# A change to a kernel

A Trainium2 kernel in raw Bass. Each change is traced through the code before it is run; then its result is given, and at the end why.

## The inputs

From the reference program:

~~~python
kernel_name = 'mk_xattn_ffn_d2_seqx_r8_df4a0a'
~~~

The reference program's inputs, by name, type and shape:

~~~text
x: float32 [64, 64, 128]
ctx_768: float32 [64, 64, 96]
mask_BxS_bf1: bool [64, 64]
mask_BxS2_bf1: bool [64, 64]
L0_xattn_Wq: float32 [128, 128]
L0_xattn_Wk: float32 [96, 128]
L0_xattn_Wv: float32 [96, 128]
L0_xattn_W_film_in: float32 [128, 256]
L0_xattn_b_film_in: float32 [256]
L0_xattn_W_film_out: float32 [128, 256]
L0_xattn_b_film_out: float32 [256]
L0_xattn_g_norm_in: float32 [128]
L0_xattn_b_norm_in: float32 [128]
L0_xattn_g_norm_out: float32 [128]
L0_xattn_b_norm_out: float32 [128]
L0_xattn_g_ffn: float32 [128]
L0_xattn_b_ffn: float32 [128]
L0_xattn_W1: float32 [128, 512]
L0_xattn_b1: float32 [512]
L0_xattn_W2: float32 [512, 128]
L0_xattn_b2: float32 [128]
L0_xattn_log_dt: float32 [128]
L0_xattn_A_re: float32 [128, 64]
L0_xattn_A_im: float32 [128, 64]
L0_xattn_C_re: float32 [128, 64]
L0_xattn_C_im: float32 [128, 64]
L0_xattn_D_skip: float32 [128]
L0_xattn_mod_gate: float32 []
L0_ffn_rw1: float32 [128, 512]
L0_ffn_rb1: float32 [512]
L0_ffn_rw2: float32 [512, 8]
L0_ffn_rb2: float32 [8]
L0_ffn_ew1: float32 [8, 128, 512]
L0_ffn_eb1: float32 [8, 512]
L0_ffn_ew2: float32 [8, 512, 128]
L0_ffn_eb2: float32 [8, 128]
L1_xattn_Wq: float32 [128, 128]
L1_xattn_bq: float32 [128]
L1_xattn_Wk: float32 [96, 128]
L1_xattn_bk: float32 [128]
L1_xattn_Wv: float32 [96, 128]
L1_xattn_bv: float32 [128]
L1_xattn_Wo: float32 [128, 128]
L1_xattn_bo: float32 [128]
L1_xattn_scale: float32 [1]
L1_ffn_Wg: float32 [8, 128]
L1_ffn_W1: float32 [8, 256, 128]
L1_ffn_b1: float32 [8, 256]
L1_ffn_A1: float32 [8, 16, 128]
L1_ffn_B1: float32 [8, 256, 16]
L1_ffn_W2: float32 [8, 128, 256]
L1_ffn_b2: float32 [8, 128]
L1_ffn_A2: float32 [8, 16, 256]
L1_ffn_B2: float32 [8, 128, 16]
L1_ffn_W3: float32 [8, 256, 128]
L1_ffn_b3: float32 [8, 256]
L1_ffn_A3: float32 [8, 16, 128]
L1_ffn_B3: float32 [8, 256, 16]
~~~

## The kernel

This version passes the check below. Parts that the changes do not touch are left out, as marked.

~~~python
from contextlib import ExitStack
import numpy as np
import concourse.bass as bass
from concourse import mybir
F32 = mybir.dt.float32
U8 = mybir.dt.uint8
I32 = mybir.dt.int32
U32 = mybir.dt.uint32
F32R = mybir.dt.float32r
ALU = mybir.AluOpType
ACT = mybir.ActivationFunctionType
AX = mybir.AxisListType
P = 128
B, T, D = 64, 64, 128
DC = 96
NT = B * T // P
TB = 4
NBLK = NT // TB
# ... lines 19 to 22 left out
HID = 512
NE = 8
CAP = 512
# ... lines 26 to 39 left out
class Steps:
    def __init__(self, eng, sem):
        self.eng, self.sem, self.n = eng, sem, 0
    def did(self, ins):
        ins.then_inc(self.sem, 1)
        self.n += 1
    def wait(self):
        self.eng.wait_ge(self.sem, self.n)
    def then(self, ins):
        self.did(ins)
        self.wait()
# ... lines 51 to 58 left out
class Marks:
    def __init__(self, eng, sem):
        self.eng, self.sem, self.n = eng, sem, 0
    def did(self, ins):
        ins.then_inc(self.sem, 1)
        self.n += 1
        return self.n
    def wait(self, n):
        self.eng.wait_ge(self.sem, n)
class Chip:
    def __init__(self, nc, ctx):
        self.nc, self.ctx = nc, ctx
        self.own, self.before = [], []
    def sb(self, name, shape, dt=F32, ctx=None):
        return (ctx or self.ctx).enter_context(self.nc.sbuf_tensor(name, shape, dt))
    def ps(self, name, shape, ctx, dt=F32):
        return ctx.enter_context(self.nc.psum_tensor(name, shape, dt))
    def sem(self, name):
        self.own.append(self.nc.alloc_semaphore(name=name))
        return self.own[-1]
# ... lines 79 to 83 left out
        self.own, self.before = [], self.own
# ... lines 85 to 103 left out
def after(eng, sem, n):
    if not isinstance(n, int) or n > 0:
        eng.wait_ge(sem, n)
def wide(ap, shape):
    return ap.to_broadcast(shape)
# ... lines 109 to 124 left out
class Fold:
    NC = HE // P
    DEPTH = 3
    def __init__(self, C, A, G, ctx):
        self.A, self.G = A, G
        NC = self.NC
        def sb(name, shape, n):
            return [C.sb(f"fold_{name}{j}", shape, ctx=ctx) for j in range(n)]
# ... lines 133 to 136 left out
        self.pst = C.ps("fold_pst", [P, 4, P], ctx)
# ... lines 138 to 145 left out
    def sync(self, sp):
        A, NC = self.A, self.NC
        def part(dst, src):
# ... lines 149 to 164 left out
        j, A = e % self.DEPTH, self.A
# ... lines 166 to 177 left out
    def product(self, pe, e):
        b, j, NC, ident = e % self.DEPTH, e % 2, self.NC, self.G.ident
# ... lines 180 to 203 left out
        G = self.G
# ... lines 205 to 208 left out
def setup(nc, C, A, G):
    with ExitStack() as ctx:
# ... lines 211 to 227 left out
        w2 = {"mv": C.sb("w_mv2", [P, NT, 2], ctx=ctx), "v": C.sb("w_v2", [P, NT], ctx=ctx), "a": w["a"], "rstd": G.rstd2, "half": G.half}
        w["half"] = G.half
        psv = C.ps("psv", [P, 512], ctx)
        pst = psv[:, 256:512]
# ... lines 232 to 238 left out
        with nc.Block() as block:
            @block.sync
            def _(sp):
# ... lines 242 to 252 left out
                for b2 in range(2):
                    src = bass.AP(m.tensor, b2 * T, [[0, T], [2 * T, NT], [1, T]])
                    sp.dma_start(mk8[T * b2:T * b2 + T, :, :], src).then_inc(s["masks"], 16)
                sp.dma_start(tm8[:], A["mask_BxS_bf1"].rearrange("(n b) t -> n (b t)", b=2)).then_inc(s["masks"], 16)
                loads = [(G.gin[:], A["L0_xattn_g_norm_in"].partition_broadcast(P)),
# ... lines 258 to 267 left out
            def _(pool):
# ... lines 269 to 282 left out
                step = Steps(pool, s["step"])
# ... lines 284 to 297 left out
                row = G.filmw[DC:DC + 1, :]
# ... lines 299 to 326 left out
            def _(act):
# ... lines 328 to 331 left out
                for name, (at, n) in VEC.items():
                    src = A[name]
                    if len(src.shape) == 1:
                        src = src.rearrange("(c p) -> c p", p=D)
                    else:
                        src = src.rearrange("e (c p) -> (e c) p", p=D)
# ... lines 338 to 368 left out
            def _(dve):
# ... lines 370 to 378 left out
                TT, TS = dve.tensor_tensor, dve.tensor_scalar
# ... lines 380 to 450 left out
def first_attention(nc, C, A, G):
    scale = 1.0 / float(np.sqrt(DH0).astype(np.float32))
    with ExitStack() as ctx:
# ... lines 454 to 456 left out
        xf, cf = two("xf", [D, P]), two("cf", [DC, P])
# ... lines 458 to 462 left out
        xn = C.sb("xn", [P, D], ctx=ctx)
# ... lines 464 to 474 left out
        with nc.Block() as block:
            @block.sync
            def _(sp):
                def rows(t):
# ... lines 479 to 565 left out
            def _(act):
                act.preload_act_table(ACT.Exp)
                copy = lambda out, in_: act.activation(out, in_, ACT.Copy)
                def slot(x):
# ... lines 570 to 582 left out
                    if qk.real():
# ... lines 584 to 587 left out
                        for h in range(H0):
                            rows = slice(DH0 * h, DH0 * h + DH0)
# ... lines 590 to 603 left out
            def _(dve):
# ... lines 605 to 625 left out
                def slot(x):
# ... lines 627 to 637 left out
                    if p.real():
                        own.wait(masked)
                        summed = own.did(dve.tensor_reduce(rs[p.j][:, 0, :], pr[p.j][:], AX.X, ALU.add))
# ... lines 641 to 659 left out
def toeplitz(G, sp, row, done):
    src = bass.AP(G.kd.tensor, T - row, [[0, 2], [P, D], [1, T]])
    whole = G.toe[:]
    pitch = whole.ap[0][0]
    dst = bass.AP(whole.tensor, whole.offset + row * pitch, [[T * pitch, 2], [T, D], [1, T]])
    sp.dma_start(dst, src).then_inc(done, 16)
def convolution(nc, C, A, G):
    CH = 16
    NG = D // CH
    with ExitStack() as ctx:
# ... lines 670 to 679 stand in the diff
                    pool.tensor_tensor(G.XT[:, :, ch], G.XT[:, :, ch], yn[g % 2][:], ALU.add).then_inc(s["y_sum"], 1)
                    pool.wait_ge(s["y_sum"], g + 1)
            @block.tensor
            def _(pe):
                for g in range(NG):
                    after(pe, s["y_film"], g - 3)
                    for c in range(CH):
                        for b2 in range(2):
                            rows = slice(T * b2, T * b2 + T)
                            mm = pe.matmul(psy[g % 4][rows, c, :], G.toe[rows, g * CH + c, :], G.XM[rows, :, g * CH + c],
                                           start=True, stop=True)
                    mm.then_inc(s["y"], 1)
            @block.vector
            def _(dve):
                for g in range(NG + 1):
                    if g < NG:
                        dve.wait_ge(s["y"], g + 1)
                        after(dve, s["y_shift"], g - 1)
                        dve.tensor_tensor(ym[g % 2][:], psy[g % 4][:].rearrange("p c b -> p b c"),
                                          G.FO[:, :, g * CH:g * CH + CH], ALU.mult).then_inc(s["y_film"], 1)
                    if g > 0:
                        q = g - 1
                        dve.wait_ge(s["y_film"], q + 1)
                        after(dve, s["y_sum"], q - 1)
                        dve.tensor_tensor(yn[q % 2][:], ym[q % 2][:], G.FO[:, :, D + q * CH:D + q * CH + CH],
                                          ALU.add).then_inc(s["y_shift"], 1)
def combine_rows(nc, C, G):
    with ExitStack() as ctx:
        ya = C.sb("comb_y", [P, 2, NT, D], ctx=ctx)
        xs = [C.sb(f"comb_xs{j}", [P, TB, D], ctx=ctx) for j in range(2)]
# ... lines 710 to 716 stand in the diff
            return slice(b * TB, (b + 1) * TB)
        with nc.Block() as block:
            @block.sync
            def _(sp):
                for b in range(NBLK):
                    for k in range(2):
                        sp.dma_start(ya[:, k, tiles(b), :], planes[:, k, tiles(b), :]).then_inc(fetched[b], 16)
            @block.gpsimd
            def _(pool):
# ... lines 726 to 732 stand in the diff
                        after(pool, s["xs"], b - 2)
                        inverse_root(pool, step, ln[(b - 1) % 2], s["root"])
            @block.vector
            def _(dve):
                step = Steps(dve, s["dve"])
                for b in range(NBLK + 1):
                    if b < NBLK:
                        x = G.X[:, tiles(b), :]
                        dve.wait_ge(s["pair"], b + 1)
                        dve.tensor_tensor(x, x, ya[:, 0, tiles(b), :], ALU.add).then_inc(s["sum"], 1)
                        dve.wait_ge(s["sum"], b + 1)
                        after(dve, s["xs"], b - 1)
                        block_statistics(dve, step, x, ln[b % 2]).then_inc(s["var"], 1)
                    if b > 0:
                        q = b - 1
                        dve.wait_ge(s["root"], q + 1)
                        after(dve, s["turned"], q - 1)
                        normalise_block(dve, xs[q % 2], G.X[:, tiles(q), :], ln[q % 2]).then_inc(s["xs"], 1)
            @block.tensor
            def _(pe):
                for b in range(NBLK):
                    pe.wait_ge(s["xs"], b + 1)
                    after(pe, s["turned_sb"], b - 1)
                    for k in range(TB):
                        mm = pe.transpose(pst[b % 2][:, k * P:(k + 1) * P], xs[b % 2][:, k, :], G.ident[:])
# ... lines 758 to 766 stand in the diff
        full = {n: C.sb(tag + n, [P, NT] + k, ctx=ctx) for n, k in (("st", [6]), ("mv", [2]), ("v", []), ("rstd", []))}
        def part(b, n=1):
            return {k: m[:, b * TB:(b + n) * TB] for k, m in full.items()} | {"half": G.half}
        HALF = NBLK // 2
        pst = [C.ps(f"{tag}pst{j}", [P, TB * P], ctx) for j in range(2)]
        s = {n: C.sem(tag + n) for n in ("var", "root", "xs", "turned", "turned_sb", "dve", "pool")}
        with nc.Block() as block:
            @block.gpsimd
            def _(pool):
                step = Steps(pool, s["pool"])
                for half in range(2):
                    pool.wait_ge(s["var"], (half + 1) * HALF)
                    inverse_root(pool, step, part(half * HALF, HALF), s["root"])
            @block.vector
            def _(dve):
                step = Steps(dve, s["dve"])
                for b in range(NBLK):
                    block_statistics(dve, step, G.X[:, b * TB:(b + 1) * TB, :], part(b)).then_inc(s["var"], 1)
                for b in range(NBLK):
                    dve.wait_ge(s["root"], b // HALF + 1)
                    after(dve, s["turned"], b - 1)
                    normalise_block(dve, xs[b % 2], G.X[:, b * TB:(b + 1) * TB, :], part(b)).then_inc(s["xs"], 1)
            @block.tensor
            def _(pe):
                for b in range(NBLK):
                    pe.wait_ge(s["xs"], b + 1)
                    after(pe, s["turned_sb"], b - 1)
                    for k in range(TB):
                        mm = pe.transpose(pst[b % 2][:, k * P:(k + 1) * P], xs[b % 2][:, k, :], G.ident[:])
                    mm.then_inc(s["turned"], 1)
            @block.scalar
            def _(act):
                act.preload_act_table(ACT.Copy)
                for b in range(NBLK):
                    act.wait_ge(s["turned"], b + 1)
                    act.activation(G.XF[:, b * TB * P:(b + 1) * TB * P], pst[b % 2][:], ACT.Copy).then_inc(s["turned_sb"], 1)
# ... lines 803 to 819 left out
def gate(dve, step, w):
# ... lines 821 to 823 left out
    step.then(dve.tensor_tensor(w["gate"], a[:], wide(w["p"][:, 0, :].unsqueeze(2), full), ALU.mult))
    step.then(dve.tensor_tensor(w["gate"], w["gate"], w["e"][:], ALU.add))
def routing_memory(C, ctx, tag, G):
    w = {"m": C.sb(tag + "m", [P, 2, NT], ctx=ctx), "e": C.sb(tag + "e", [P, NT, NE], ctx=ctx),
         "idx": C.sb(tag + "idx", [P, NT], ctx=ctx), "d": C.sb(tag + "d", [P, NT], ctx=ctx),
         "oh": [C.sb(tag + f"oh{k}", [P, NT, NE], ctx=ctx) for k in range(2)],
         "p": C.sb(tag + "p", [P, 2, NT], ctx=ctx), "gate": G.gate[:]}
    return w
def first_mlp_and_router(nc, C, A, G):
    gv, bv = VEC["L0_xattn_g_ffn"][0], VEC["L0_xattn_b_ffn"][0]
    b1, rb1 = VEC["L0_xattn_b1"][0], VEC["L0_ffn_rb1"][0]
    NH = HID // P
# ... lines 836 to 844 stand in the diff
        hs, rs = two("mlp_hs", [P, NH, TB * P]), two("rt_rs", [P, NH, TB * P])
        nb = C.sb("mlp_nb", [P, TB, D], ctx=ctx)
        st = [{n: C.sb(f"mlp_ln{q}_{n}", sh, ctx=ctx) for n, sh in (("st", [P, TB, 6]), ("mv", [P, TB, 2]), ("v", [P, TB]),
               ("a", [P, TB]), ("rstd", [P, TB]))} | {"half": G.half} for q in range(3)]
        lg = C.sb("rt_lg", [P, NT, NE], ctx=ctx)
# ... lines 850 to 852 left out
        NS2, NI = NE * CAP // P, 2 * NT
        count_i, count = (C.sb("rt_count" + n, [P, P], dt=k, ctx=ctx) for n, k in (("_i", I32), ("", F32)))
        name_i, name = (C.sb("rt_name" + n, [P, NI], dt=k, ctx=ctx) for n, k in (("_i", I32), ("", F32)))
        spare_i, spare = (C.sb("rt_spare" + n, [P, NS2], dt=k, ctx=ctx) for n, k in (("_i", I32), ("", F32)))
        slot, high, low = (C.sb("rt_" + n, [P, NI], ctx=ctx) for n in ("slot", "high", "low"))
# ... lines 858 to 876 stand in the diff
            return 0 <= t < NBLK
# ... lines 878 to 891 stand in the diff
                    q = NI * D // 4
                    sp.dma_start(cleared[:, k * q:(k + 1) * q], zeros[:]).then_inc(s["cleared"], 16)
                rows = G.rows.rearrange("(p t) d -> p t d", p=P)
                for b in range(NBLK):
                    sp.wait_ge(s["xn"], b + 1)
                    sp.dma_start(rows[:, b * TB:(b + 1) * TB, :], G.XT[:, b * TB:(b + 1) * TB, :]).then_inc(s["rows"], 16)
                sp.wait_ge(s["cleared"], 4 * 16)
# ... lines 899 to 915 stand in the diff
                            pool.wait_ge(var[q], b + 1)
                            inverse_root(pool, step, st[q], root[q])
                    if blk(t + 2):
                        rows = slice((t + 2) * TB, (t + 3) * TB)
# ... lines 920 to 934 stand in the diff
                        pe.wait_ge(s["xs"], t + 2)
                        after(pe, s["xf"], t + 1)
                        after(pe, s["xf1"], t - 2)
                        for k in range(TB):
                            mm = pe.transpose(pst[:, k * P:(k + 1) * P], xs[j][:, k, :], G.ident[:])
                        mm.then_inc(s["turned"], 1)
                    if blk(t):
                        pe.wait_ge(s["xf"], t + 1)
                        for c in range(NH):
                            after(pe, r_sb[c], t - 2)
                            pe.matmul(psh[c][:], w1[:, c * P:(c + 1) * P], xf[t % 2][:], start=True, stop=True).then_inc(h_ps[c], 1)
# ... lines 946 to 960 left out
                    if blk(t):
                        after(pe, s["y_taken"], t - 1)
                        for c in range(NH):
                            pe.wait_ge(h_sb[c], t + 1)
                            for k in range(TB):
                                mm = pe.matmul(psy[t % 2][:, k, :], hs[t % 2][:, c, k * P:(k + 1) * P], w2[:, c, :],
                                               start=(c == 0 and k == 0), stop=(c == NH - 1), skip_group_check=True)
                        mm.then_inc(s["y"], 1)
                    if blk(t - 2):
                        b = t - 2
                        pe.wait_ge(s["xf1"], b + 1)
                        for c in range(NH):
                            after(pe, h_sb[c], min(t + 1, NBLK))
                            pe.matmul(psh[c][:], rw1[:, c * P:(c + 1) * P], xf1[b % 2][:], start=True, stop=True).then_inc(r_ps[c], 1)
# ... lines 975 to 981 stand in the diff
                pe.matmul(psl[:, 1, :, :], G.ones[:], run[1][:], start=False, stop=True).then_inc(s["pos"], 1)
                pe.wait_ge(s["named"], 1)
# ... lines 984 to 991 stand in the diff
                for t in range(-1, NBLK + 3):
                    if blk(t + 1):
                        act.wait_ge(s["turned"], t + 2)
                        act.activation(xf[(t + 1) % 2][:], pst[:], ACT.Identity, scale=G.vec[:, gv:gv + 1],
                                       bias=G.vec[:, bv:bv + 1]).then_inc(s["xf"], 1)
                    if blk(t):
                        for c in range(NH):
                            act.wait_ge(h_ps[c], t + 1)
                            act.activation(hs[t % 2][:, c, :], psh[c][:], ACT.Gelu, bias=G.vec[:, b1 + c:b1 + c + 1]).then_inc(h_sb[c], 1)
                    if blk(t - 3):
                        b = t - 3
                        act.wait_ge(s["logits"], b + 1)
                        act.activation(lgt[:, b * TB:(b + 1) * TB, :].rearrange("p k t -> p (k t)"), psg[:], ACT.Copy).then_inc(s["logits_sb"], 1)
                    if blk(t - 2):
                        b = t - 2
                        act.wait_ge(s["turned1"], b + 1)
                        act.activation(xf1[b % 2][:], pst[:], ACT.Identity).then_inc(s["xf1"], 1)
                        for c in range(NH):
                            act.wait_ge(r_ps[c], b + 1)
# ... lines 1011 to 1020 stand in the diff
                        x, xt = (m[:, last * TB:(last + 1) * TB, :] for m in (G.X, G.XT))
                        dve.wait_ge(root[2], last + 1)
                        normalise_block(dve, xt, x, st[2]).then_inc(s["xn"], 1)
                    if blk(t + 2):
                        b = t + 2
                        x = G.XT[:, b * TB:(b + 1) * TB, :]
                        after(dve, s["xs"], b)
                        block_statistics(dve, step, x, st[0]).then_inc(var[0], 1)
                    if blk(close):
                        xt = G.XT[:, close * TB:(close + 1) * TB, :]
                        dve.wait_ge(s["y"], close + 1)
                        dve.wait_ge(s["biased"], close + 1)
                        dve.tensor_tensor(xt, xt, psy[close % 2][:], ALU.add).then_inc(s["y_taken"], 1)
                        dve.wait_ge(s["y_taken"], close + 1)
# ... lines 1035 to 1052 left out
                dve.wait_ge(s["summed"], 1)
                step.then(dve.tensor_tensor(lg[:], psl[:, 0, :, :], wide(rb2[:].unsqueeze(1), [P, NT, NE]), ALU.add))
                two_largest(dve, step, C, G, lg[:], w, G.iota8)
                dve.sem_inc(s["d"], 1)
# ... lines 1057 to 1059 left out
                src, k = 0, 1
                while k < NT:
                    dve.tensor_copy(run[1 - src][:, 0:k, :], run[src][:, 0:k, :])
                    step.then(dve.tensor_tensor(run[1 - src][:, k:NT, :], run[src][:, k:NT, :], run[src][:, 0:NT - k, :], ALU.add))
                    src, k = 1 - src, 2 * k
                assert src == 1
# ... lines 1066 to 1072 stand in the diff
                step.then(TT(sel[:], psl[:, 1, :, :], wide(base[:].unsqueeze(1), [P, NT, NE]), ALU.add))
                step.then(TT(sel[:], sel[:], w["e"][:], ALU.mult))
                for k in range(2):
                    step.then(TT(lg[:], w["oh"][k][:], sel[:], ALU.mult))
                    step.then(dve.tensor_reduce(slot[:, k * NT:(k + 1) * NT], lg[:], AX.X, ALU.add))
                step.then(TS(high[:], slot[:], 1.0 / P, -64.5 / P, ALU.mult, ALU.add))
                step.then(TS(high[:], high[:], ROUND, None, ALU.add))
                step.then(TS(high[:], high[:], ROUND, None, ALU.subtract))
                step.did(dve.scalar_tensor_tensor(low[:], high[:], -float(P), slot[:], ALU.mult, ALU.add))
                TT(column[:], wide(count[:, 0:NS2].unsqueeze(1), [P, NI, NS2]), wide(high[:].unsqueeze(2), [P, NI, NS2]),
# ... lines 1083 to 1097 stand in the diff
                step.then(TT(home[:], home[:], names, ALU.add))
                step.did(dve.tensor_copy(G.source[:], source[:]))
                step.then(dve.tensor_copy(G.home[:], home[:]))
def prepare_biases(C, A, tag, name, ctx):
# ... lines 1102 to 1113 left out
def add_gated_biases(nc, C, G, tag, memory):
    with ExitStack() as ctx:
        gs, bd = memory
        gt = C.sb(tag + "gt", [P, NBLK, P], ctx=ctx)
        pst = [C.ps(f"{tag}pst{j}", [P, NBLK // 2, P], ctx) for j in range(2)]
        psy = [C.ps(f"{tag}psy{j}", [P, TB, D], ctx) for j in range(6)]
        s = {n: C.sem(tag + n) for n in ("gs", "turned", "turned_sb", "y", "x")}
        with nc.Block() as block:
            @block.tensor
            def _(pe):
                pe.wait_ge(s["gs"], 1)
                for half in range(2):
                    for k in range(NBLK // 2):
                        b = half * (NBLK // 2) + k
                        mm = pe.transpose(pst[half][:, k, :], gs[:, b, :, :].rearrange("p k e -> p (k e)"), G.ident[:])
                    mm.then_inc(s["turned"], 1)
                for b in range(NBLK):
                    pe.wait_ge(s["turned_sb"], b // (NBLK // 2) + 1)
                    after(pe, s["x"], b - len(psy) + 1)
                    pe.matmul(psy[b % len(psy)][:], gt[:, b, :], bd[:], start=True, stop=True).then_inc(s["y"], 1)
            @block.scalar
            def _(act):
                for half in range(2):
                    act.wait_ge(s["turned"], half + 1)
                    act.activation(gt[:, half * NBLK // 2:(half + 1) * NBLK // 2, :], pst[half][:], ACT.Copy).then_inc(s["turned_sb"], 1)
            @block.vector
            def _(dve):
                dve.tensor_copy(gs[:, :, :, 0:NE], G.gate[:].rearrange("p (b k) e -> p b k e", k=TB)).then_inc(s["gs"], 1)
                for b in range(NBLK):
                    dve.wait_ge(s["y"], b + 1)
                    rows = G.X[:, b * TB:(b + 1) * TB, :]
                    dve.tensor_tensor(rows, rows, psy[b % len(psy)][:], ALU.add).then_inc(s["x"], 1)
def first_experts(nc, C, A, G):
    eb1 = VEC["L0_ffn_eb1"][0]
    S = CAP // P
# ... lines 1149 to 1155 stand in the diff
        b2 = C.sb("ex_b2", [1, NE, D], ctx=ctx)
        psh = [C.ps(f"ex_psh{c}", [P, CAP], ctx) for c in range(4)]
        pst = C.ps("ex_pst", [P, CAP], ctx)
        psy = [C.ps(f"ex_psy{j}", [P, S, D], ctx) for j in range(2)]
        s = {n: C.sem("ex_" + n) for n in ("turned", "turned_sb", "y", "y_sb", "b2")}
# ... lines 1161 to 1167 stand in the diff
            def _(sp):
                for e in range(NE):
                    j = e % 2
                    if e >= 2:
                        sp.wait_ge(s["y"], e - 1)
                    sp.dma_start(w1[j][:], A["L0_ffn_ew1"][e]).then_inc(loaded[j], 16)
                    sp.dma_start(w2[j][:], A["L0_ffn_ew2"][e].rearrange("(c p) d -> p c d", p=P)).then_inc(loaded[j], 16)
                    if e == 0:
                        sp.dma_start(b2[:], A["L0_ffn_eb2"].rearrange("(a e) d -> a e d", a=1)).then_inc(s["b2"], 16)
# ... lines 1177 to 1206 stand in the diff
                    j = e % 2
                    pe.wait_ge(loaded[j], (e // 2 + 1) * 32)
                    pe.wait_ge(s["turned_sb"], e + 1)
                    for c in range(4):
                        after(pe, h_sb[c], e)
                        pe.matmul(psh[c][:], w1[j][:, c * P:(c + 1) * P], xt[j][:], start=True, stop=True).then_inc(h_ps[c], 1)
                    if e + 1 < NE:
                        turn(e + 1)
                    after(pe, s["y_sb"], e - 1)
                    pe.wait_ge(s["b2"], 16)
                    pe.matmul(psy[j][:], G.onesrow[:], wide(b2[:, e:e + 1, :], [1, S, D]), start=True, stop=False, skip_group_check=True)
# ... lines 1218 to 1224 left out
            def _(act):
                act.preload_act_table(ACT.Relu)
                for e in range(NE):
                    after(act, s["y"], e - 1)
                    for c in range(4):
                        act.wait_ge(h_ps[c], e + 1)
                        v = eb1 + 4 * e + c
                        act.activation(hs[e % 2][:, c, :], psh[c][:], ACT.Relu, bias=G.vec[:, v:v + 1]).then_inc(h_sb[c], 1)
            @block.vector
            def _(dve):
                def keep_rows(e):
# ... lines 1236 to 1245 stand in the diff
                    if e > 0:
                        keep_rows(e - 1)
                keep_rows(NE - 1)
def second_attention(nc, C, A, G):
# ... lines 1250 to 1252 left out
    with ExitStack() as ctx:
# ... lines 1254 to 1278 left out
        with nc.Block() as block:
            @block.sync
            def _(sp):
                for dst, name in ((wq, "Wq"), (wk, "Wk"), (wv, "Wv"), (wo, "Wo")):
                    sp.dma_start(dst[:], A["L1_xattn_" + name]).then_inc(s["weights"], 16)
                sp.dma_start(bo[:], A["L1_xattn_bo"].partition_broadcast(P)).then_inc(s["weights"], 16)
                sp.dma_start(sca[:], A["L1_xattn_scale"].partition_broadcast(P)).then_inc(s["weights"], 16)
            @block.gpsimd
            def _(pool):
                step = Steps(pool, s["pool"])
                step.then(pool.memset(m4[:], 1.0))
                for g in range(4):
                    rows = m4[32 * g:32 * g + 32, :]
# ... lines 1292 to 1300 left out
                def slot(x):
# ... lines 1302 to 1317 left out
                    if x.real():
                        if x.t == 0:
                            pool.wait_ge(s["const"], 1)
                        row = G.X[:, x.t, :]
# ... lines 1322 to 1325 left out
            def _(pe):
                pe.wait_ge(s["weights"], 96)
                pe.matmul(pso[:, 384:512], wide(G.vec[:, bvi:bvi + 1], [P, P]), wo[:], start=True, stop=True).then_inc(s["const_ps"], 1)
                def slot(x):
                    a, g, c, d = x.by(3), x.by(1), x.by(-1), x.by(-2)
                    if g.real():
# ... lines 1332 to 1334 left out
                        for half in range(2):
                            for b in range(2):
                                for h in range(2):
                                    rows = slice(64 * half + 32 * h, 64 * half + 32 * h + 32)
# ... lines 1339 to 1389 left out
            def _(act):
# ... lines 1391 to 1393 left out
                ident = ACT.Identity
# ... lines 1395 to 1428 left out
            def _(dve):
# ... lines 1430 to 1435 left out
                def slot(x):
# ... lines 1437 to 1463 left out
                    if d.real():
                        row = G.X[:, d.t, :]
# ... lines 1466 to 1473 left out
def second_router(nc, C, A, G, clear, load):
    with ExitStack() as ctx:
# ... lines 1476 to 1480 left out
        psl = C.ps("g1_psl", [P, NT, NE], ctx)
# ... lines 1482 to 1484 left out
            def _(sp):
                sp.dma_start(wg[:], A["L1_ffn_Wg"]).then_inc(s["wg"], 16)
                load(sp)
            @block.gpsimd
            def _(pool):
                clear(pool)
            @block.tensor
            def _(pe):
                pe.wait_ge(s["wg"], 16)
                pe.transpose(psw[:], wg[:], G.ident[0:NE, 0:NE]).then_inc(s["wg_ps"], 1)
                pe.wait_ge(s["wg_sb"], 1)
                for t in range(NT):
                    mm = pe.matmul(psl[:, t, :], G.XF[:, t * P:(t + 1) * P], wgt[:], start=True, stop=True)
                mm.then_inc(s["logits"], 1)
            @block.scalar
            def _(act):
                act.preload_act_table(ACT.Exp)
                act.wait_ge(s["wg_ps"], 1)
                act.activation(wgt[:], psw[:], ACT.Copy).then_inc(s["wg_sb"], 1)
                act.wait_ge(s["d"], 1)
                act.activation(w["d"][:], w["d"][:], ACT.Exp).then_inc(s["exp"], 1)
            @block.vector
            def _(dve):
                step = Steps(dve, s["dve"])
                dve.wait_ge(s["logits"], 1)
                step.then(dve.tensor_copy(lg[:], psl[:]))
                two_largest(dve, step, C, G, lg[:], w, G.iota8)
                dve.sem_inc(s["d"], 1)
                dve.wait_ge(s["exp"], 1)
                weigh(dve, step, w)
                gate(dve, step, w)
def second_experts(nc, C, A, G):
    b1i, b3i = VEC["L1_ffn_b1"][0], VEC["L1_ffn_b3"][0]
    NC = HE // P
    with ExitStack() as ctx:
# ... lines 1520 to 1525 left out
        psh = [[C.ps(f"e1_ps{m}{c}", [P, TB * P], ctx) for c in range(NC)] for m in (1, 3)]
        psy = [C.ps(f"e1_psy{j}", [P, TB, D], ctx) for j in range(2)]
# ... lines 1528 to 1531 left out
        with nc.Block() as block:
# ... lines 1533 to 1544 left out
            def _(sp):
                ov = G.out.rearrange("(n b) t d -> (b t) n d", b=2)
                for b in range(NBLK):
                    rows = slice(b * TB, (b + 1) * TB)
                    sp.wait_ge(s["y_sum"], (NE - 1) * NBLK + b + 1)
                    sp.dma_start(ov[:, rows, :], G.X[:, rows, :]).then_inc(s["stored"], 16)
                sp.wait_ge(s["stored"], NBLK * 16)
# ... lines 1552 to 1581 left out
            def _(act):
                act.preload_act_table(ACT.Silu)
                def slot(e, b, n, j):
                    for c in range(NC):
                        k = b1i + NC * e + c
                        act.wait_ge(h_ps[0][c], n + 1)
                        act.activation(sg[j][:, c, :], psh[0][c][:], ACT.Silu, bias=G.vec[:, k:k + 1]).then_inc(silu[c], 1)
                experts(act, slot)
            @block.gpsimd
            def _(pool):
                for b in range(NBLK):
                    t = slice(b * TB * P, (b + 1) * TB * P)
                    pool.wait_ge(s["x_high"], b + 1)
                    pool.tensor_tensor(XL[:, t], G.XF[:, t], XH[:, t].bitcast(F32), ALU.subtract).then_inc(s["x_low"], 1)
                for e in range(NE):
                    pool.wait_ge(s["w_high"], e + 1)
                    pool.tensor_tensor(wl[e % 2][:], G.w13[:, e, :, :, :], wh[e % 2][:].bitcast(F32), ALU.subtract).then_inc(s["w_low"], 1)
            @block.vector
            def _(dve):
                def cut(e):
                    dve.tensor_copy(wh[e % 2][:], G.w13[:, e, :, :, :]).then_inc(s["w_high"], 1)
                def take(e, b, n, j):
# ... lines 1604 to 1606 left out
                    for k in range(TB):
                        row = G.X[:, bass.ds(b * TB + k, 1), :].rearrange("p a d -> p (a d)")
# ... lines 1609 to 1630 left out
def program(nc, A, out, last=99):
    with ExitStack() as ctx:
        C, G = Chip(nc, ctx), Globals()
        G.kd = nc.dram_tensor("s4d_kernel", (D, P), F32, kind="Internal").ap()
        G.rows = nc.dram_tensor("rows", (B * T, D), F32, kind="Internal").ap()
        G.planes = nc.dram_tensor("planes", (1 + 2 * B * T + NE * CAP, D), F32, kind="Internal").ap()
        G.out = out
        G.X = C.sb("X", [P, NT, D])
        G.XT = C.sb("XT", [P, NT, D])
        G.ctxT = C.sb("ctxT", [DC, B * T])
        G.ident = C.sb("ident", [P, P])
        G.triu = C.sb("triu", [P, P])
        G.ones = C.sb("ones", [P, P])
        G.onesrow = C.sb("onesrow", [1, P])
        G.iota8 = C.sb("iota8", [P, NE])
        G.vec = C.sb("vec", [P, NVEC])
        G.tmask = C.sb("tmask", [P, NT])
        G.mg = C.sb("mg", [P, 1])
        G.dt = C.sb("dt", [P, 1])
        G.rstd2 = C.sb("rstd2", [P, NT])
# ... lines 1651 to 1656 stand in the diff
            G.pen = C.sb("pen", [P, NT, T], ctx=early)
            G.gin = C.sb("gin", [P, D], ctx=early)
            G.bin = C.sb("bin", [P, D], ctx=early)
# ... lines 1660 to 1670 left out
                convolution(nc, C, A, G)
                C.end_phase()
        with ExitStack() as late:
# ... lines 1674 to 1680 stand in the diff
            if last >= 6:
                first_experts(nc, C, A, G)
                C.end_phase()
# ... lines 1684 to 1714 left out
~~~

## The check

Each version is built for the chip and then run in the instruction-level simulator with its race detector on. The run must end, and the outputs must be finite and agree with the reference within bounds. A version can fail by a data race, a semaphore race, a deadlock, NaN or inf, wrong values, a read of memory that it has not written, or a refusal by the build. The simulator fills memory that was never written with NaN and refuses most reads of bytes that still belong to an earlier tile.

## Change 1, to the kernel above

~~~diff
--- before.py
+++ after.py
@@ -670,10 +670,24 @@
         psy = [C.ps(f"psy{j}", [P, CH, NT], ctx) for j in range(4)]
         ym = [C.sb(f"ym{j}", [P, NT, CH], ctx=ctx) for j in range(2)]
         yn = [C.sb(f"yn{j}", [P, NT, CH], ctx=ctx) for j in range(2)]
-        s = {n: C.sem("conv_" + n) for n in ("y", "y_film", "y_shift", "y_sum")}
+        s = {n: C.sem("conv_" + n) for n in ("y", "y_film", "y_shift", "y_sum", "padded", "weights")}
         with nc.Block() as block:
+            @block.sync
+            def _(sp):
+                sp.wait_ge(s["padded"], 1)
+                m = G.mlp
+                loads = ((m["w1"][:], A["L0_xattn_W1"]), (m["w2"][:], A["L0_xattn_W2"].rearrange("(c p) d -> p c d", p=P)),
+                         (m["b2"][:], A["L0_xattn_b2"].partition_broadcast(P)),
+                         (m["gout"][:], A["L0_xattn_g_norm_out"].partition_broadcast(P)),
+                         (m["bout"][:], A["L0_xattn_b_norm_out"].partition_broadcast(P)),
+                         (m["rw1"][:], A["L0_ffn_rw1"]), (m["rw2"][:, :, 0:NE], A["L0_ffn_rw2"].rearrange("(c p) e -> p c e", p=P)),
+                         (m["rb2"][:], A["L0_ffn_rb2"].partition_broadcast(P)))
+                for dst, src in loads:
+                    sp.dma_start(dst, src).then_inc(s["weights"], 16)
+                sp.wait_ge(s["weights"], 16 * len(loads))
             @block.gpsimd
             def _(pool):
+                pool.memset(G.mlp["rw2"][:], 0.0).then_inc(s["padded"], 1)
                 for g in range(NG):
                     ch = slice(g * CH, g * CH + CH)
                     pool.wait_ge(s["y_shift"], g + 1)
@@ -710,7 +724,7 @@
         ln = [{n: C.sb(f"comb_{n}{j}", [P, TB] + k, ctx=ctx) for n, k in (("st", [6]), ("mv", [2]), ("v", []), ("rstd", []))} | {"half": G.half}
               for j in range(2)]
         pst = [C.ps(f"comb_pst{j}", [P, TB * P], ctx) for j in range(2)]
-        s = {n: C.sem("comb_" + n) for n in ("pair", "sum", "var", "root", "xs", "turned", "turned_sb", "dve", "pool")}
+        s = {n: C.sem("comb_" + n) for n in ("scaled", "pair", "sum", "var", "root", "xs", "turned", "turned_sb", "dve", "pool")}
         fetched = [C.sem(f"comb_fetched{b}") for b in range(NBLK)]
         planes = G.planes[1:1 + 2 * B * T, :].rearrange("(k p t) d -> p k t d", k=2, p=P)
         def tiles(b):
@@ -726,7 +740,7 @@
                 step = Steps(pool, s["pool"])
                 for b in range(NBLK + 1):
                     if b < NBLK:
-                        pool.wait_ge(fetched[b], 2 * 16)
+                        pool.wait_ge(s["scaled"], b + 1)
                         pool.tensor_tensor(ya[:, 0, tiles(b), :], ya[:, 0, tiles(b), :], ya[:, 1, tiles(b), :], ALU.add).then_inc(s["pair"], 1)
                     if b > 0:
                         pool.wait_ge(s["var"], b)
@@ -758,9 +772,17 @@
                     mm.then_inc(s["turned"], 1)
             @block.scalar
             def _(act):
-                for b in range(NBLK):
-                    act.wait_ge(s["turned"], b + 1)
-                    act.activation(G.XF[:, b * TB * P:(b + 1) * TB * P], pst[b % 2][:], ACT.Copy).then_inc(s["turned_sb"], 1)
+                for b in range(NBLK + 2):
+                    if b < NBLK:
+                        act.wait_ge(fetched[b], 2 * 16)
+                        for k in range(2):
+                            for t in range(b * TB, (b + 1) * TB):
+                                m = act.activation(ya[:, k, t, :], ya[:, k, t, :], ACT.Copy, scale=G.prob[:, k, t:t + 1])
+                        m.then_inc(s["scaled"], 1)
+                    if b >= 2:
+                        q = b - 2
+                        act.wait_ge(s["turned"], q + 1)
+                        act.activation(G.XF[:, q * TB * P:(q + 1) * TB * P], pst[q % 2][:], ACT.Copy).then_inc(s["turned_sb"], 1)
 def turn_rows(nc, C, G, tag):
     with ExitStack() as ctx:
         xs = [C.sb(f"{tag}xs{j}", [P, TB, D], ctx=ctx) for j in range(2)]
@@ -836,9 +858,8 @@
     with ExitStack() as ctx:
         def two(name, shape):
             return [C.sb(f"{name}{j}", shape, ctx=ctx) for j in range(2)]
-        w1, rw1 = C.sb("w1", [D, HID], ctx=ctx), C.sb("rw1", [D, HID], ctx=ctx)
-        w2, rw2 = C.sb("w2", [P, NH, D], ctx=ctx), C.sb("rw2", [P, NH, 32], ctx=ctx)
-        pick = C.sb("rt_pick", [P, NE], ctx=ctx)
+        w1, rw1, w2, rw2, b2, gout, bout, rb2 = (G.mlp[n] for n in ("w1", "rw1", "w2", "rw2", "b2", "gout", "bout", "rb2"))
+        pick = C.sb("rt_pick", [P, 32], ctx=ctx)
         lgt = G.XF[:].rearrange("p (n t) -> p n t", t=P)
         b2, gout, bout, rb2 = (C.sb(n, [P, k], ctx=ctx) for n, k in (("b2", D), ("gout", D), ("bout", D), ("rb2", NE)))
         xs, xf, xf1 = two("mlp_xs", [P, TB, D]), two("mlp_xf", [D, TB * P]), two("rt_xf", [D, TB * P])
@@ -858,19 +879,20 @@
         column = C.sb("rt_column", [P, NI, NS2], ctx=ctx)
         second, vacant, source, home = (C.sb("rt_" + n, [P, NS2], ctx=ctx) for n in ("second", "vacant", "source", "home"))
         zeros = C.sb("rt_zeros", [P, NI * D // 4], ctx=ctx)
-        w = routing_memory(C, ctx, "rt_", G)
-        given = G.XF[:].rearrange("p (i q s) -> p i q s", q=2, s=NS2)
+        w = routing_memory(C, ctx, "rt_", G) | {"p": G.prob}
+        given = G.XF[:].rearrange("p (q i s) -> p q i s", q=2, s=NS2)[:, 0]
+        part = C.sb("rt_part", [P, P], ctx=ctx)
         row = [m[:].rearrange("p c n -> p (c n)").rearrange("p (i r) -> p i r", r=P) for m in (*hs, *rs)]
         pst = C.ps("mlp_pst", [P, TB * P], ctx)
         psh = [C.ps(f"mlp_psh{c}", [P, TB * P], ctx) for c in range(NH)]
         psy = [C.ps(f"mlp_psy{j}", [P, TB, D], ctx) for j in range(2)]
         psg = C.ps("rt_psg", [P, TB * P], ctx)
         psl = psh[0][:].rearrange("p (a n e) -> p a n e", a=2, n=NT)
-        pstab = psh[1][:, 0:2 * NS2].rearrange("p (q s) -> p q s", q=2)
+        pstab = psh[1][:, 0:NS2]
         s = {n: C.sem("mlp_" + n) for n in (
-            "weights", "xs", "turned", "xf", "y", "y_taken", "biased", "xn", "turned1", "xf1", "logits", "logits_sb", "summed", "pick", "padded",
+            "xs", "turned", "xf", "y", "y_taken", "biased", "xn", "turned1", "xf1", "logits", "logits_sb", "summed", "pick",
             "d", "exp", "sel", "pos", "dve", "pool", "counts", "zeros", "cleared", "rows",
-            "column", "weights01", "named", "weighed", "row", "table")}
+            "column", "named", "row", "parts", "parts_sb", "table")}
         var, root = ([C.sem(f"mlp_{n}{q}") for q in range(3)] for n in ("var", "root"))
         h_ps, h_sb, r_ps, r_sb = ([C.sem(f"mlp_{n}{c}") for c in range(NH)] for n in ("h_ps", "h_sb", "r_ps", "r_sb"))
         def blk(t):
@@ -878,14 +900,6 @@
         with nc.Block() as block:
             @block.sync
             def _(sp):
-                sp.wait_ge(s["padded"], 1)
-                for dst, src in ((w1[:], A["L0_xattn_W1"]), (w2[:], A["L0_xattn_W2"].rearrange("(c p) d -> p c d", p=P)),
-                                 (b2[:], A["L0_xattn_b2"].partition_broadcast(P)),
-                                 (gout[:], A["L0_xattn_g_norm_out"].partition_broadcast(P)),
-                                 (bout[:], A["L0_xattn_b_norm_out"].partition_broadcast(P)),
-                                 (rw1[:], A["L0_ffn_rw1"]), (rw2[:, :, 0:NE], A["L0_ffn_rw2"].rearrange("(c p) e -> p c e", p=P)),
-                                 (rb2[:], A["L0_ffn_rb2"].partition_broadcast(P))):
-                    sp.dma_start(dst, src).then_inc(s["weights"], 16)
                 sp.wait_ge(s["zeros"], 1)
                 cleared = G.planes[1:1 + 2 * B * T, :].rearrange("(p r) d -> p (r d)", p=P)
                 for k in range(4):
@@ -899,17 +913,15 @@
                 sp.wait_ge(s["rows"], NBLK * 16)
             @block.gpsimd
             def _(pool):
-                pool.memset(rw2[:], 0.0).then_inc(s["padded"], 1)
                 step = Steps(pool, s["pool"])
-                step.then(pool.tensor_tensor(pick[:], G.ident[:, 0:NE], G.ident[:, 32:32 + NE], ALU.add))
+                step.then(pool.tensor_tensor(pick[:], G.ident[:, 0:32], G.ident[:, 32:64], ALU.add))
                 for c in range(2, NH):
-                    step.then(pool.tensor_tensor(pick[:], pick[:], G.ident[:, 32 * c:32 * c + NE], ALU.add))
+                    step.then(pool.tensor_tensor(pick[:], pick[:], G.ident[:, 32 * c:32 * c + 32], ALU.add))
                 pool.sem_inc(s["pick"], 1)
                 pool.iota(count_i[:], pattern=[[1, P]], base=0, channel_multiplier=0).then_inc(s["counts"], 1)
                 pool.iota(name_i[:], pattern=[[B * T, 2], [1, NT]], base=1, channel_multiplier=NT).then_inc(s["counts"], 1)
                 pool.iota(spare_i[:], pattern=[[P, NS2]], base=1 + 2 * B * T, channel_multiplier=1).then_inc(s["counts"], 1)
                 pool.memset(zeros[:], 0.0).then_inc(s["zeros"], 1)
-                pool.wait_ge(s["weights"], 8 * 16)
                 for t in range(-2, NBLK + 1):
                     for q, b in ((0, t + 2), (1, t - 1), (2, t - 1)):
                         if blk(b):
@@ -920,15 +932,8 @@
                         pool.wait_ge(s["xs"], t + 3)
                         pool.tensor_tensor(G.XT[:, rows, :], G.XT[:, rows, :], wide(b2[:].unsqueeze(1), [P, TB, D]), ALU.add)
                         pool.tensor_tensor(G.X[:, rows, :], G.X[:, rows, :], wide(bout[:].unsqueeze(1), [P, TB, D]), ALU.add).then_inc(s["biased"], 1)
-                pool.wait_ge(s["weights01"], 1)
-                pool.wait_ge(s["column"], 1)
-                step.did(pool.tensor_tensor(given[:, :, 0, :], column[:], wide(name[:].unsqueeze(2), [P, NI, NS2]), ALU.mult))
-                step.did(pool.tensor_tensor(given[:, :, 1, :], column[:], wide(w["p"][:].rearrange("p k n -> p (k n)").unsqueeze(2), [P, NI, NS2]), ALU.mult))
-                step.wait()
-                pool.sem_inc(s["named"], 1)
             @block.tensor
             def _(pe):
-                pe.wait_ge(s["weights"], 8 * 16)
                 for t in range(-1, NBLK + 3):
                     if blk(t + 1):
                         j = (t + 1) % 2
@@ -975,7 +980,7 @@
                 pe.wait_ge(s["pick"], 1)
                 pe.wait_ge(s["logits_sb"], NBLK)
                 for t in range(NT):
-                    mm = pe.matmul(psl[:, 0, t, :], lgt[:, t, :], pick[:], start=True, stop=True)
+                    mm = pe.matmul(psl[:, 0, t, :], lgt[:, t, :], pick[:, 0:NE], start=True, stop=True)
                 mm.then_inc(s["summed"], 1)
                 pe.wait_ge(s["sel"], 1)
                 pe.matmul(psl[:, 1, :, :], G.triu[:], sel[:], start=True, stop=False)
@@ -984,8 +989,12 @@
                 for i in range(NI):
                     if i % (NI // 4) == 0:
                         pe.wait_ge(s["row"], i // (NI // 4) + 1)
-                    mm = pe.matmul(pstab, row[i // (NI // 4)][:, i % (NI // 4), :], given[:, i, :, :], start=i == 0, stop=i == NI - 1)
-                mm.then_inc(s["table"], 1)
+                    g = 32 * (i % 4)
+                    mm = pe.matmul(psg[g:g + 32, 0:P], given[:, i, :], row[i // (NI // 4)][:, i % (NI // 4), :],
+                                   start=i < 4, stop=i >= NI - 4, skip_group_check=True)
+                mm.then_inc(s["parts"], 1)
+                pe.wait_ge(s["parts_sb"], 1)
+                pe.matmul(pstab, part[:], pick[:], start=True, stop=True).then_inc(s["table"], 1)
             @block.scalar
             def _(act):
                 act.preload_act_table(ACT.Gelu)
@@ -1011,10 +1020,11 @@
                             act.activation(rs[b % 2][:, c, :], psh[c][:], ACT.Relu, bias=G.vec[:, rb1 + c:rb1 + c + 1]).then_inc(r_sb[c], 1)
                 act.wait_ge(s["d"], 1)
                 act.activation(w["d"][:], w["d"][:], ACT.Exp).then_inc(s["exp"], 1)
+                act.wait_ge(s["parts"], 1)
+                act.activation(part[:], psg[:, 0:P], ACT.Copy).then_inc(s["parts_sb"], 1)
             @block.vector
             def _(dve):
                 step = Steps(dve, s["dve"])
-                dve.wait_ge(s["weights"], 8 * 16)
                 for t in range(-2, NBLK + 2):
                     close, last = t - 1, t - 2
                     if blk(last):
@@ -1066,7 +1076,6 @@
                 dve.sem_inc(s["sel"], 1)
                 dve.wait_ge(s["exp"], 1)
                 weigh(dve, step, w)
-                dve.sem_inc(s["weights01"], 1)
                 TS, TT = dve.tensor_scalar, dve.tensor_tensor
                 dve.wait_ge(s["pos"], 1)
                 step.did(TS(w["e"][:], psl[:, 1, :, :], float(CAP), None, ALU.is_lt))
@@ -1083,15 +1092,16 @@
                    ALU.is_equal).then_inc(s["column"], 1)
                 step.wait()
                 step.then(TS(low[:], low[:], -1.0, None, ALU.add))
+                dve.wait_ge(s["column"], 1)
+                TT(given, column[:], wide(name[:].unsqueeze(2), [P, NI, NS2]), ALU.mult).then_inc(s["named"], 1)
                 n = NI // 4
                 for q in range(4):
                     TT(row[q], wide(count[:].unsqueeze(1), [P, n, P]), wide(low[:, q * n:(q + 1) * n].unsqueeze(2), [P, n, P]),
                        ALU.is_equal).then_inc(s["row"], 1)
-                names = pstab[:, 0, :]
+                names = pstab
                 dve.wait_ge(s["table"], 1)
                 step.did(TS(second[:], names, float(B * T) + 0.5, None, ALU.is_gt))
-                step.did(TS(vacant[:], names, 0.5, None, ALU.is_lt))
-                step.then(dve.tensor_copy(G.weight[:], pstab[:, 1, :]))
+                step.then(TS(vacant[:], names, 0.5, None, ALU.is_lt))
                 step.did(dve.scalar_tensor_tensor(source[:], second[:], -float(B * T), names, ALU.mult, ALU.add))
                 step.then(TT(home[:], vacant[:], spare[:], ALU.mult))
                 step.did(TS(source[:], source[:], -1.0, 0.0, ALU.add, ALU.max))
@@ -1149,7 +1159,8 @@
     with ExitStack() as ctx:
         w1 = [C.sb(f"ew1{j}", [D, HID], ctx=ctx) for j in range(2)]
         w2 = [C.sb(f"ew2{j}", [P, 4, D], ctx=ctx) for j in range(2)]
-        xr = [C.sb(f"ex_rows{j}", [P, S, D], ctx=ctx) for j in range(2)]
+        AHEAD = 4
+        xr = [C.sb(f"ex_rows{j}", [P, S, D], ctx=ctx) for j in range(AHEAD)]
         xt = [C.sb(f"ex_turned{j}", [D, CAP], ctx=ctx) for j in range(2)]
         hs = [C.sb(f"ex_hs{j}", [P, 4, CAP], ctx=ctx) for j in range(2)]
         ys = [C.sb(f"ex_ys{j}", [P, S, D], ctx=ctx) for j in range(2)]
@@ -1161,7 +1172,7 @@
         h_ps = [C.sem(f"ex_h_ps{c}") for c in range(4)]
         h_sb = [C.sem(f"ex_h_sb{c}") for c in range(4)]
         loaded = [C.sem(f"ex_weights{j}") for j in range(2)]
-        rows = [C.sem(f"ex_rows_loaded{j}") for j in range(2)]
+        rows = [C.sem(f"ex_rows_loaded{j}") for j in range(AHEAD)]
         kept = [C.sem(f"ex_kept{j}") for j in range(2)]
         with nc.Block() as block:
             @block.sync
@@ -1177,30 +1188,30 @@
             @block.gpsimd
             def _(pool):
                 def fetch(e):
-                    after(pool, s["turned"], e - 1)
+                    after(pool, s["turned"], e - AHEAD + 1)
                     for k in range(S):
-                        pool.indirect_dma_start(xr[e % 2][:, k, :], None, G.rows,
+                        pool.indirect_dma_start(xr[e % AHEAD][:, k, :], None, G.rows,
                                                 bass.IndirectOffsetOnAxis(ap=G.source[:, S * e + k:S * e + k + 1], axis=0)
-                                                ).then_inc(rows[e % 2], 16)
-                fetch(0)
-                fetch(1)
+                                                ).then_inc(rows[e % AHEAD], 16)
+                for e in range(AHEAD):
+                    fetch(e)
                 for e in range(NE):
                     j = e % 2
-                    if e + 2 < NE:
-                        fetch(e + 2)
                     pool.wait_ge(s["y_sb"], e + 1)
                     for k in range(S):
                         pool.indirect_dma_start(G.planes, bass.IndirectOffsetOnAxis(ap=G.home[:, S * e + k:S * e + k + 1], axis=0),
                                                 ys[j][:, k, :], None).then_inc(kept[j], 16)
+                    if e + AHEAD < NE:
+                        fetch(e + AHEAD)
                 for j in range(2):
                     pool.wait_ge(kept[j], NE // 2 * S * 16)
             @block.tensor
             def _(pe):
                 def turn(e):
-                    pe.wait_ge(rows[e % 2], (e // 2 + 1) * S * 16)
+                    pe.wait_ge(rows[e % AHEAD], (e // AHEAD + 1) * S * 16)
                     after(pe, s["turned_sb"], e)
                     for k in range(S):
-                        mm = pe.transpose(pst[:, k * P:(k + 1) * P], xr[e % 2][:, k, :], G.ident[:])
+                        mm = pe.transpose(pst[:, k * P:(k + 1) * P], xr[e % AHEAD][:, k, :], G.ident[:])
                     mm.then_inc(s["turned"], 1)
                 turn(0)
                 for e in range(NE):
@@ -1236,10 +1247,7 @@
                     j = e % 2
                     dve.wait_ge(s["y"], e + 1)
                     after(dve, kept[j], e // 2 * S * 16)
-                    for k in range(S):
-                        n = S * e + k
-                        m = dve.tensor_scalar(ys[j][:, k, :], psy[j][:, k, :], G.weight[:, n:n + 1], None, ALU.mult)
-                    m.then_inc(s["y_sb"], 1)
+                    dve.tensor_copy(ys[j][:], psy[j][:]).then_inc(s["y_sb"], 1)
                 for e in range(NE):
                     dve.wait_ge(s["turned"], e + 1)
                     dve.tensor_copy(xt[e % 2][:], pst[:]).then_inc(s["turned_sb"], 1)
@@ -1651,6 +1659,8 @@
         G.half = C.sb("minus_half", [P, NT])
         G.w13 = C.sb("w13_folded", [D, NE, 2, HE // P, P])
         G.w2 = C.sb("w2_folded", [P, NE, HE // P, D])
+        G.mlp = {n: C.sb("mlp_" + n, k) for n, k in (("w1", [D, HID]), ("rw1", [D, HID]), ("w2", [P, HID // P, D]),
+                 ("rw2", [P, HID // P, 32]), ("b2", [P, D]), ("gout", [P, D]), ("bout", [P, D]), ("rb2", [P, NE]))}
         with ExitStack() as early:
             G.XM = C.sb("XM", [P, NT, D], ctx=early)
             G.FO = C.sb("FO", [P, NT, 256], ctx=early)
@@ -1674,7 +1684,7 @@
             G.XF = C.sb("XF", [D, B * T], ctx=late)
             G.gate = C.sb("gate", [P, NT, NE], ctx=late)
             G.source, G.home = (C.sb(n, [P, NE * CAP // P], dt=U32, ctx=late) for n in ("slot_source", "slot_home"))
-            G.weight = C.sb("slot_weight", [P, NE * CAP // P], ctx=late)
+            G.prob = C.sb("prob", [P, 2, NT], ctx=late)
             if last >= 3:
                 first_mlp_and_router(nc, C, A, G)
                 C.end_phase()
~~~

### Trace

1. The diff, in its order.
 - `convolution`: semaphores `padded`, `weights`; a new sync block loads eight tensors into `G.mlp`; pool gains a memset of `G.mlp["rw2"]`.
 - `combine_rows`: semaphore `scaled`; scalar multiplies `ya` in place by `G.prob`; the pool wait moves from `fetched` to `scaled`.
 - `first_mlp_and_router` allocations: `w1, rw1, w2, rw2, b2, gout, bout, rb2` come from `G.mlp`; `pick` widens to 32; `p` becomes `G.prob`; `given` becomes half of XF; `part` is new; `pstab` shrinks to 32 columns.
 - Its engines: loads, memset and all `weights` waits go; the logits matmul slices `pick`; the table is formed in four 32-partition groups of `psg`, copied to `part`, then folded by `pick`; vector builds `given`; `G.weight` is no longer written.
 - `first_experts`: `AHEAD = 4` row buffers and semaphores; fetch order moves; the weighted copy becomes `tensor_copy`.
 - `program`: adds `G.mlp`, swaps `G.weight` for `G.prob`.

2. Convolution loads. Pool executes `pool.memset(G.mlp["rw2"][:], 0.0).then_inc(s["padded"], 1)`, and sync waits for 1 before any load. The rw2 load writes columns 0:8 of 32, so columns 8:32 keep zero. Eight loads each add 16, and sync waits for 128, which only all eight completions can give. Could the MLP phase start before they land? Sync itself waits inside the Block, ahead of the phase's end. The bytes named `mlp_*` are written in time.

3. Who writes each name that the MLP phase reads? The new line binds eight names to `G.mlp`. Two lines lower an unchanged line still stands: `b2, gout, bout, rb2 = (C.sb(n, [P, k], ctx=ctx) for n, k in (("b2", D), ("gout", D), ("bout", D), ("rb2", NE)))`. Python executes it second, so those four names leave `G.mlp` and point at fresh allocations "b2", "gout", "bout", "rb2". `w1`, `rw1`, `w2`, `rw2` stay with the loaded tensors. Does anything fill the fresh four? The old sync loop did, with `(b2[:], A["L0_xattn_b2"].partition_broadcast(P))` and its siblings, and that loop is removed. The new loop writes `m["b2"][:]`, another tensor.

4. First read of them. Pool runs t=-2, with `blk(0)` true, so rows = slice(0, 4). After `pool.wait_ge(s["xs"], 1)` it executes `G.XT[:, rows, :] + wide(b2[:].unsqueeze(1), [P, TB, D])`. That reads 512 bytes per partition of fresh "b2". The following instruction reads fresh `bout`. Lines left out cannot plausibly load them: the only left-out ranges in this function's engines are 946 to 960 on tensor, between MLP matmuls, and 1035 to 1052 and 1057 to 1059 on vector, after the first trips. In this printed block the sync queue shows its DMAs, with none to `b2`.

5. What do the bytes hold? The late scope opens after the early one closes. Late tensors before the MLP scope take XF 16384 bytes, gate 1024, source and home 128 each, prob 256: 17920. `pick` adds 128. If the stack reuses the early region, whose first tensors are XM (16384) and FO (32 x 256 x 4 = 32768), then "b2" begins near 18048, inside old FO bytes. Those still belong to an earlier tile. If placement differs, the bytes could be unwritten and hold NaN. In both cases pool reads memory that its own tile never received. The read occurs on block 0, whatever the schedule.

6. Second reader: `wide(rb2[:].unsqueeze(1), [P, NT, NE])` on vector reads the fresh rb2 at the logits, later than step 4. It is the same fault.

7. Table rewrite. NI=64, NS2=32. XF has 4096 columns; q=2, i=64, s=32 multiply to 4096, so `given` takes columns 0:2048. It overlaps `lgt`, which the summed matmuls read; vector waits on `summed` before `given` is written. For i=0..3, g=0,32,64,96 with start=True; each clears bits only in its own quadrant, as the Trainium skill's PSUM page states for zero regions. i=4 again lands in quadrant 0 with start=False and accumulates. i=60..63 close. Each group uses a row buffer of 16 products, signalled by `row`. `part` is 128 x 128, `pick[:]` 128 x 32, so `pstab` is [128, 32] as the comparisons expect. Matmuls complete in order, so `parts` on the last one covers all four quadrants. This closes.

8. The removed `weights01` and `weighed` waits guarded pool's product with `p`, which is also gone. Vector now waits `column` before reading column, and `named` counts 1 on its product. Tensor's `wait_ge(s["named"], 1)` is met.

9. `combine_rows`: scalar does b=0 and b=1 scaling, then at b=2 scales block 2 and waits `turned` 1. Block 0 needs only scaled 2, so there is no cycle. At b=8 and 9 it only drains q=6 and 7. Pool at b waits scaled b+1, after both fetches (32). In-place writes complete in FIFO order on scalar. `G.prob` is written by `weigh` through `w["p"]` in the earlier phase and lives in `late`.

10. Experts: `fetch(4)` needs turned 1, because 4-4+1=1; it is issued after y_sb 1, which follows turn(0). `turn(4)` waits rows[0] at (1+1)*4*16=128, two fetches' worth. Last, e=7: rows[3] also 128. Buffers 0 and 4 share one semaphore, but fetch(4) follows turned 1, itself after the first 64 arrived. `kept` indexing is unchanged.

11. Weighing. The loads, combine pipeline, grouped table and experts close. The rebinding in step 3 leaves `b2` and `bout` with no writer, and pool reads them in its first block on every schedule. The FO overlap from step 5 makes refusal of the read likelier than NaN propagating, and even unwritten bytes make the first fault the uninitialised read. The forecast is a failure on reading memory never written under that tile or still another tile's.

Verdict before the run: it reads memory that it has not written, or goes out of bounds (chance of passing: 3 in 100).

### Result

The version read memory that it had not written, or went out of bounds.

~~~text
RuntimeError: Attempt to read data for sbuf tensor b2 (id: 120) accessed memory that's potentially conflicting with
  - FO (line 73, 
~~~

## Trying a fix

Steps 3 to 5 found it. The message's `b2` (id 120) is the fresh tensor of the rebinding, not `mlp_b2`, and `FO` is the earlier tile of step 5. The text stops at "line 73," inside the `FO` entry. Deleting the rebinding also cures `gout`, `bout` and `rb2`.

~~~diff
--- before.py
+++ after.py
@@ -862,5 +862,4 @@
         pick = C.sb("rt_pick", [P, 32], ctx=ctx)
         lgt = G.XF[:].rearrange("p (n t) -> p n t", t=P)
-        b2, gout, bout, rb2 = (C.sb(n, [P, k], ctx=ctx) for n, k in (("b2", D), ("gout", D), ("bout", D), ("rb2", NE)))
         xs, xf, xf1 = two("mlp_xs", [P, TB, D]), two("mlp_xf", [D, TB * P]), two("rt_xf", [D, TB * P])
         hs, rs = two("mlp_hs", [P, NH, TB * P]), two("rt_rs", [P, NH, TB * P])
~~~

All eight names now stay with `G.mlp`, whose loads sync awaits at 128 before `convolution` ends, and the shapes match the deleted ones. Space only shrinks, by 1568 bytes per partition before padding. The risk lies in what the first fault hid: vector now reads `name`, whose conversion is left out, and the grouped table, the scaling and the four row buffers run for the first time. Their printed waits and counts close, so a pass is likely. Chance of passing: 88 in 100.

The patched version passed the check.

The pass confirms that the deleted line was the fault and that nothing hidden behind it fails the check. It is a cure: all four names reach loaded tensors, and the change keeps its early loads, grouped table, scaling and four row buffers whole, with no wait added. The left-out conversion of `name` raised no fault. The patched version was not run on a chip. No other printed rebinding needs mending.

## Why change 1 failed

The rule comes from the code: a Python name refers to its last binding, and a load fills only the tensor that it names. Before the change the same allocation line was protected by the MLP phase's own sync loop, which loaded those local names, and by the waits on `weights` for 8 * 16. On a chip, by the code, stale bytes would enter as biases and norm parameters (not run).

The trace in hindsight. The forecast of the failure was right, and step 3 decided it. Step 3's "Two lines lower" is false: the rebinding stands three lines lower, after `pick` and `lgt`. Step 7's "Each group uses a row buffer of 16 products" is false: each 32-partition group takes 16 products, four from each of four buffers. Step 8's "`weighed` waits" is false: only the semaphore name is dropped, and no such wait is printed as removed. Step 10's "Buffers 0 and 4" is false: there are four buffers, 0 to 3, and fetches 0 and 4 share buffer 0. Step 4 partly rested on left-out lines. Its "after the first trips" is likely false for 1035 to 1052: they begin inside vector's loop, no printed line increments `s["xs"]` of this phase, and vector at t = -1 already waits for it at 1, so that increment likely comes in the first trip, before pool's read. Step 5's conditional placement is settled by the message naming `FO`.

To carry over. When tensors move from a local allocation to an earlier shared one, check that no old allocation line below the new binding rebinds the same names, and match each reader's tensor with the tensor that the moved loads write.
